# Conditions under which the sync queue reloads the FFN weight staging buffer between steps

A Trainium2 kernel in raw Bass, reviewed for correctness before it was run.

## The reference

~~~python
import numpy as np
import jax
import jax.numpy as jnp
def _softmax(x, axis=-1):
    return jax.nn.softmax(x, axis=axis)
def _gelu(x):
    return jax.nn.gelu(x, approximate=True)
def _silu(x):
    return jax.nn.silu(x)
def _sigmoid(x):
    return jax.nn.sigmoid(x)
def _layernorm(x, axis=-1, eps=1e-05):
    m = jnp.mean(x, axis=axis, keepdims=True)
    v = jnp.var(x, axis=axis, keepdims=True)
    return (x - m) / jnp.sqrt(v + eps)
def _scatter_add(tgt, idx, src, axis=0):
    return tgt.at[idx].add(src)
def _segment_sum(src, seg, n):
    return jax.ops.segment_sum(src, seg, n)
kernel_name = 'mk_macaron_d1_jaxref_r8_652b7c'
def setup_inputs(seed: int=0):
    np.random.seed(seed)
    _w = jnp.asarray
    def _L0_attn_setup():
        import jax, jax.numpy as jnp
        import numpy as np
        import math
        B, S, DM = (1, 256, 512)
        H, HKV, HD = (32, 8, 128)
        EPS = 1e-06
        NEG_INF = -1e+30
        def _alibi_slopes(n_heads: int) -> np.ndarray:
            start = 2 ** (-2 ** (-(math.log2(n_heads) - 3)))
            return np.array([start * start ** i for i in range(n_heads)], dtype=np.float32)
        def _rmsnorm(t, w):
            tf = t.astype(jnp.float32)
            inv = jax.lax.rsqrt(jnp.mean(tf * tf, axis=-1, keepdims=True) + EPS)
            return (tf * inv * w).astype(t.dtype)
        key = jax.random.key(seed)
        ks = jax.random.split(key, 5)
        std = 0.02
        return {'x': jax.random.normal(ks[0], (B, S, DM), dtype=jnp.float32), 'Wq': jax.random.normal(ks[1], (H * HD, DM), dtype=jnp.float32) * std, 'Wk': jax.random.normal(ks[2], (HKV * HD, DM), dtype=jnp.float32) * std, 'Wv': jax.random.normal(ks[3], (HKV * HD, DM), dtype=jnp.float32) * std, 'Wo': jax.random.normal(ks[4], (H * HD, DM), dtype=jnp.float32).T * (std / math.sqrt(2 * 32)), 'q_norm_w': jnp.ones((HD,), dtype=jnp.float32), 'k_norm_w': jnp.ones((HD,), dtype=jnp.float32)}
    _L0_attn_in = _L0_attn_setup()
    def _L0_ffn_setup():
        import jax, jax.numpy as jnp
        import numpy as np
        B, S, H, I, R = (4, 32, 512, 1792, 4)
        def _anemll_linear(x, w, su, sv):
            w_eff = w * (su @ sv)
            return jnp.einsum('bsh,oh->bso', x, w_eff)
        key = jax.random.key(seed)
        ks = jax.random.split(key, 10)
        sd = 0.02
        return {'x': jax.random.normal(ks[0], (B, S, H), dtype=jnp.float32), 'gate_w': jax.random.normal(ks[1], (I, H), dtype=jnp.float32) * sd, 'gate_su': jax.random.normal(ks[2], (I, R), dtype=jnp.float32) * 0.5, 'gate_sv': jax.random.normal(ks[3], (R, H), dtype=jnp.float32) * 0.5, 'up_w': jax.random.normal(ks[4], (I, H), dtype=jnp.float32) * sd, 'up_su': jax.random.normal(ks[5], (I, R), dtype=jnp.float32) * 0.5, 'up_sv': jax.random.normal(ks[6], (R, H), dtype=jnp.float32) * 0.5, 'down_w': jax.random.normal(ks[7], (H, I), dtype=jnp.float32) * sd, 'down_su': jax.random.normal(ks[8], (H, R), dtype=jnp.float32) * 0.5, 'down_sv': jax.random.normal(ks[9], (R, I), dtype=jnp.float32) * 0.5}
    _L0_ffn_in = _L0_ffn_setup()
    _d = {'L0_attn_x': _L0_attn_in['x'], 'L0_attn_Wq': _L0_attn_in['Wq'], 'L0_attn_Wk': _L0_attn_in['Wk'], 'L0_attn_Wv': _L0_attn_in['Wv'], 'L0_attn_Wo': _L0_attn_in['Wo'], 'L0_attn_q_norm_w': _L0_attn_in['q_norm_w'], 'L0_attn_k_norm_w': _L0_attn_in['k_norm_w'], 'L0_ffn_gate_w': _L0_ffn_in['gate_w'], 'L0_ffn_gate_su': _L0_ffn_in['gate_su'], 'L0_ffn_gate_sv': _L0_ffn_in['gate_sv'], 'L0_ffn_up_w': _L0_ffn_in['up_w'], 'L0_ffn_up_su': _L0_ffn_in['up_su'], 'L0_ffn_up_sv': _L0_ffn_in['up_sv'], 'L0_ffn_down_w': _L0_ffn_in['down_w'], 'L0_ffn_down_su': _L0_ffn_in['down_su'], 'L0_ffn_down_sv': _L0_ffn_in['down_sv']}
    _x0 = _d['L0_attn_x']
    _d['L0_attn_x'] = jax.random.normal(jax.random.fold_in(jax.random.key(seed), 1), (2, 512, 512), dtype=_x0.dtype)
    del _x0
    return _d
def reference(L0_attn_x, L0_attn_Wq, L0_attn_Wk, L0_attn_Wv, L0_attn_Wo, L0_attn_q_norm_w, L0_attn_k_norm_w, L0_ffn_gate_w, L0_ffn_gate_su, L0_ffn_gate_sv, L0_ffn_up_w, L0_ffn_up_su, L0_ffn_up_sv, L0_ffn_down_w, L0_ffn_down_su, L0_ffn_down_sv):
    def _L0_attn_ref(x, Wq, Wk, Wv, Wo, q_norm_w, k_norm_w):
        import jax, jax.numpy as jnp
        import numpy as np
        import math
        B, S, DM = (1, 256, 512)
        H, HKV, HD = (32, 8, 128)
        EPS = 1e-06
        NEG_INF = -1e+30
        def _alibi_slopes(n_heads: int) -> np.ndarray:
            start = 2 ** (-2 ** (-(math.log2(n_heads) - 3)))
            return np.array([start * start ** i for i in range(n_heads)], dtype=np.float32)
        def _rmsnorm(t, w):
            tf = t.astype(jnp.float32)
            inv = jax.lax.rsqrt(jnp.mean(tf * tf, axis=-1, keepdims=True) + EPS)
            return (tf * inv * w).astype(t.dtype)
        b, s, _ = x.shape
        G = H // HKV
        q = (x @ Wq.T).reshape(b, s, H, HD).transpose(0, 2, 1, 3)
        k = (x @ Wk.T).reshape(b, s, HKV, HD).transpose(0, 2, 1, 3)
        v = (x @ Wv.T).reshape(b, s, HKV, HD).transpose(0, 2, 1, 3)
        q = _rmsnorm(q, q_norm_w)
        k = _rmsnorm(k, k_norm_w)
        qg = q.reshape(b, HKV, G, s, HD)
        scores = jnp.einsum('bkgqd,bksd->bkgqs', qg, k) / math.sqrt(HD)
        slopes = jnp.asarray(_alibi_slopes(H)).reshape(HKV, G)
        pos = jnp.arange(s, dtype=jnp.float32)
        rel = pos[None, :] - pos[:, None]
        bias = jnp.where(rel > 0, NEG_INF, slopes[:, :, None, None] * rel)
        attn = jax.nn.softmax(scores + bias[None], axis=-1)
        out = jnp.einsum('bkgqs,bksd->bkgqd', attn, v)
        out = out.reshape(b, H, s, HD).transpose(0, 2, 1, 3).reshape(b, s, H * HD)
        return out @ Wo.T
    def _L0_ffn_ref(x, gate_w, gate_su, gate_sv, up_w, up_su, up_sv, down_w, down_su, down_sv):
        import jax, jax.numpy as jnp
        import numpy as np
        B, S, H, I, R = (4, 32, 512, 1792, 4)
        def _anemll_linear(x, w, su, sv):
            w_eff = w * (su @ sv)
            return jnp.einsum('bsh,oh->bso', x, w_eff)
        a = _anemll_linear(x, gate_w, gate_su, gate_sv)
        b = _anemll_linear(x, up_w, up_su, up_sv)
        d = jax.nn.silu(a) * b
        return _anemll_linear(d, down_w, down_su, down_sv)
    x = L0_attn_x
    x = x + 0.5 * _L0_ffn_ref(_layernorm(x, axis=-1), L0_ffn_gate_w, L0_ffn_gate_su, L0_ffn_gate_sv, L0_ffn_up_w, L0_ffn_up_su, L0_ffn_up_sv, L0_ffn_down_w, L0_ffn_down_su, L0_ffn_down_sv)
    x = x + _L0_attn_ref(_layernorm(x, axis=-1), L0_attn_Wq, L0_attn_Wk, L0_attn_Wv, L0_attn_Wo, L0_attn_q_norm_w, L0_attn_k_norm_w)
    x = x + 0.5 * _L0_ffn_ref(_layernorm(x, axis=-1), L0_ffn_gate_w, L0_ffn_gate_su, L0_ffn_gate_sv, L0_ffn_up_w, L0_ffn_up_su, L0_ffn_up_sv, L0_ffn_down_w, L0_ffn_down_su, L0_ffn_down_sv)
    return x
_drawn_inputs = setup_inputs
def setup_inputs(seed=0):
    import zlib
    import numpy as np
    out = dict(_drawn_inputs(seed))
    spreads = {'L0_attn_q_norm_w': (1.0, 0.2), 'L0_attn_k_norm_w': (1.0, 0.2)}
    factors = {}
    for name, (base, spread) in spreads.items():
        noise = np.random.default_rng([zlib.crc32(name.encode()), seed]).standard_normal(out[name].shape)
        drawn = base * np.exp(spread * noise) if base else spread * noise
        out[name] = jnp.asarray(drawn.astype(out[name].dtype))
    for name, factor in factors.items():
        out[name] = (out[name] * factor).astype(out[name].dtype)
    return out
~~~

## The kernel before

This version failed with a data race:

~~~text
RaceCondition: Single-core race (core 0)
READ(raw_late) without proper synchronization with prior op WRITE(raw_late) that updates w_in_gu0 to 160, but this READ only waited on w_in_gu0 >= 144. The prior op is SDMA packets on HWDGE queue of SP (qSPDynamicHW) engines 0,1,2,3,4,5,6,7,8,9,10,11,12,13,14,15 (#92 on engine 0).
Prior Instruction I-16453 :  SP DMACopy wait:S[w_out_gu0]>=48 out=[dt.float32@raw_late_set:[[3072, 128], [1, 1024]]] in=[dt.float32@scaled_set+786432:[[3072, 128], [1, 1024]]] queue=qSPDynamicHW mode=Copy oob_is_err=True cce_op=AluOpType.bypass single_packet=False ant_dge_precooked=True  update:S[w_in_gu0]+=16
Current Instruction I-11364 : ACT TensorCopy wait:S[full5]>=130 out=[dt.float32r@w_h_late_set:[[3072, 128], [1, 512]]] in=[dt.float32@raw_late_set:[[3072, 128], [1, 512]]]  update:S[ffn_hi]++1
~~~

Parts that the change does not touch are left out, as marked.

~~~python
import itertools
from collections import namedtuple
from contextlib import ExitStack
import numpy as np
import concourse.bass as bass
from concourse import mybir
F32, F32R, I32 = mybir.dt.float32, mybir.dt.float32r, mybir.dt.int32
ALU = mybir.AluOpType
ACT = mybir.ActivationFunctionType
AX = mybir.AxisListType
P = 128
BANKS = 8
B, S, DM = 2, 512, 512
KC = DM // P
TB = S // P
H, HKV, HD = 32, 8, 128
G = H // HKV
QW = G * HD
QKW = QW + HD
QKVW = QKW + HD
FI = 1792
R = 4
CH = 2
STACK = 2 * 4 * R
STEPS = FI // P // CH
KINDS = ("gu0", "gu1", "down")
NK = len(KINDS)
LN_EPS, RMS_EPS = 1e-5, 1e-6
MASKED = -1e30
NEWTONS = 3
ROOT_MAGIC = 1597463007.0
SLOPE0 = 2 ** -(2 ** -(np.log2(H) - 3))
assert abs(SLOPE0 ** G - 0.5) < 1e-12
COLS = dict(gu0=2 * DM, gu1=2 * DM, down=CH * DM)
START = dict(gu0=0, gu1=2 * DM, down=4 * DM)
FFN_W = 4 * DM + CH * DM
BLOCK = 2 * 2 * P
assert FFN_W == KC * QKVW and G * DM <= FFN_W
SEVEN = {1: ("a11", "b11", "y"), 2: ("a12", "b21", "x"), 6: ("s2", "t2", "y"), 5: ("s1", "t1", "z"),
         7: ("s3", "t3", "y"), 4: ("a22", "t4", "y"), 3: ("s4", "b22", "z")}
Y_BANKS, Z_BANKS = range(0, 2), range(2, 4)
PLAIN = (0, STEPS - 1), (0,)
A = ("a11", "a12", "a21", "a22")
MIXES = ("t1", "t2", "t3", "t4")
GATED = ((0, 0), (1, 1), (1, 0), (0, 1))
UNITS = HKV * B * TB
LEAD = 4
CHUNKS = KC + 2
AHEAD = CHUNKS - KC
Result = namedtuple("Result", "bank nth")
def build(nc, scaled, x, ffn_w, ffn_fac, ffn_fix, factor_lo, w_qkv, w_o, norm_w, out):
# ... lines 52 to 54 left out
    with ExitStack() as ctx:
        def sb(name, shape, dt=F32, stack=ctx):
            return stack.enter_context(nc.sbuf_tensor(name, [P, *shape], dt))
        def semaphore(name):
            return ctx.enter_context(nc.semaphore(name))
        full = [semaphore(f"full{i}") for i in range(BANKS)]
        evac = [semaphore(f"evac{i}") for i in range(BANKS)]
        banks = [ctx.enter_context(nc.psum_tensor(f"bank{i}", [P, 512], F32)) for i in range(BANKS)]
        x_in = [semaphore(f"x_in{t}") for t in range(B * TB)]
        fix_in, norm_in, x_out = semaphore("fix_in"), semaphore("norm_in"), semaphore("x_out")
        w_in = {k: semaphore(f"w_in_{k}") for k in (*KINDS, "qkv", "o")}
        w_out = {k: semaphore(f"w_out_{k}") for k in KINDS}
        fac_in = {k: semaphore(f"fac_in_{k}") for k in KINDS}
        fix_hi, fac_hi, ffn_hi, qkv_hi, o_hi = (semaphore(f"{n}_hi") for n in ("fix", "fac", "ffn", "qkv", "o"))
        xn_hi, d_hi_done, kT_hi_done, qT_hi_done, probT_hi_done, oT_hi_done = (
            semaphore(f"{n}_hi_done") for n in ("xn", "d", "kT", "qT", "probT", "oT"))
        rows_copied, v_hi_done, exp_done, prob_done = (semaphore(n) for n in ("rows_copied", "v_hi_done", "exp_done", "prob_done"))
        fix_lo, fac_lo, ffn_lo, qkv_lo, o_lo = (semaphore(f"{n}_lo") for n in ("fix", "fac", "ffn", "qkv", "o"))
        xn_pool_done = semaphore("xn_pool_done")
        squares_done, rows_normed, bias_done, q_scale_done, ident_done, zeroed = (
            semaphore(n) for n in ("squares_done", "rows_normed", "bias_done", "q_scale_done", "ident_done", "zeroed"))
        weights_mixed, whole_done = semaphore("weights_mixed"), semaphore("whole_done")
        mix_done, mix_hi_done, mix_lo_done, silu_done, product_done = (
            semaphore(n) for n in ("mix_done", "mix_hi_done", "mix_lo_done", "silu_done", "product_done"))
        xn_done, d_done, sums_done, root_done, ln_root_done, inverse_done, own = (
            semaphore(n) for n in ("xn_done", "d_done", "sums_done", "root_done", "ln_root_done", "inverse_done", "own"))
# ... lines 81 to 86 left out
        ROOTS = 2 * (G + 1)
# ... lines 88 to 96 left out
        LEFT, RIGHT = lo_rows[:, 0:1], lo_rows[:, 1:2]
# ... lines 98 to 150 left out
        SCALES = [(0, kind) for kind in KINDS] + [(1, kind) for kind in KINDS] + [(2, "gu0"), (2, "gu1")]
# ... lines 152 to 154 left out
        SPLITS = []
# ... lines 156 to 186 left out
        XN_DVE = [(L, b, t) for L, b in ((0, 0), (0, 1), (1, 0), (1, 1), (2, 1)) for t in range(TB)]
        XN_POOL = [(2, 0, t) for t in range(TB)]
        LN_ORDER = [(0, 0, 0), (0, 1, 0), (1, 0, 0), (1, 1, 0), (2, 0, 0), (2, 1, 0)]
        MIX_ORDER = (0, 2, 1, 3)
# ... lines 191 to 453 left out
        def scalar_program():
# ... lines 455 to 679 left out
            def slot(n):
                g, at = divmod(n, B * TB)
                soon = G if unit(n)[2] == 0 or n + LEAD < UNITS else G // 2 if unit(n)[2] == 1 else G - 1
                exponentials(n, range(soon))
                if n:
# ... lines 685 to 732 left out
        def vector_program():
# ... lines 734 to 767 left out
            def normalize(L, b, blocks=range(TB)):
                dve.wait_ge(ln_root_done, LN_ORDER.index((L, b, blocks[0])) + 1)
                for t in blocks:
                    if L or b:
                        r = results["xn", L if b else L - 1, 1 - b, t]
                        dve.wait_ge(full[r.bank], r.nth)
# ... lines 774 to 1039 left out
            turn_normed(0, 0)
            scale_weights(0, "gu1")
            scale_weights(0, "down")
            for t in range(TB, B * TB):
                dve.wait_ge(x_in[t], 16)
                statistics(t)
            normal_roots(0, 1)
            ffn_first(0)
            ffn_second(0)
            for s in range(2, STEPS - 1):
                ffn_step(0, s)
            ffn_last(0)
            from_ffn_to_attention()
            for n in range(UNITS):
                slot(n)
            weigh_values(UNITS - 1)
            project_out(UNITS - 1)
            output_statistics(UNITS - 2)
            output_statistics(UNITS - 1)
            normal_roots(2, 1)
            ffn_first(1)
            ffn_second(1)
            for s in range(2, STEPS - 0):
                ffn_step(1, s)
            ffn_last(1)
        def pool_program():
            def rest(lo, raw, hi):
                return pool.tensor_tensor(lo, raw, hi.bitcast(F32), ALU.subtract)
            def stack_factors(s, kind):
                pool.wait_ge(fac_hi, SCALES.index((s, kind)) + 1)
                rest(fac[kind], fac_raw[kind], fac[kind]).then_inc(fac_lo, 1)
            def split(p, s, *blocks):
                for block in blocks:
                    raw, h, l = place(p, block)
                    pool.wait_ge(ffn_hi, split_nth(p, s, block) + 1)
                    rest(l, raw, h).then_inc(ffn_lo, 1)
            def mix_weights(p, s, first=True, second=True):
                if p == 0:
                    r = results["scale", s, "gu1", 1]
                    pool.wait_ge(evac[r.bank], r.nth)
                else:
                    pool.wait_ge(w_in["gu0"], 16 * (STEPS + s + 1))
                    pool.wait_ge(w_in["gu1"], 16 * (STEPS + s + 1))
                    if s == 1:
                        r = results["out", UNITS - 1]
                        pool.wait_ge(full[r.bank], r.nth)
                if s > 1:
                    pool.wait_ge(ffn_lo, split_nth(p, s - 1, "s4") + 1)
                a11, a12, a21, a22, s1, s2, s3, s4 = (place(p, block)[0] for block in (*A, "s1", "s2", "s3", "s4"))
                before = 4 * sevens(p, s) - 4
                if first:
                    pool.tensor_tensor(s1, a21, a22, ALU.add).then_inc(weights_mixed, 1)
                    pool.wait_ge(weights_mixed, before + 1)
                    pool.tensor_tensor(s2, s1, a11, ALU.subtract).then_inc(weights_mixed, 1)
                if second:
                    pool.tensor_tensor(s3, a11, a21, ALU.subtract).then_inc(weights_mixed, 1)
                    pool.wait_ge(weights_mixed, before + 2)
                    pool.tensor_tensor(s4, a12, s2, ALU.subtract).then_inc(weights_mixed, 1)
            def whole_tokens(p):
                r = results["xn", 2 * p, 0, TB - 1]
                pool.wait_ge(evac[r.bank], r.nth)
                r = results["xn", 2 * p, 1, TB - 1]
                pool.wait_ge(full[r.bank], r.nth)
                for k in (0, 2):
                    pool.tensor_tensor(whole[0][:, k:k + 2, :], xnT_hi[:, k:k + 2, 0:S].bitcast(F32), xnT_lo[:, k:k + 2, 0:S].bitcast(F32),
                                       ALU.add).then_inc(whole_done, 1)
            def normalize(L, b):
                pool.wait_ge(ln_root_done, LN_ORDER.index((L, b, 0)) + 1)
                for t in range(TB):
                    r = results["xn", L - 1, 1, t]
                    pool.wait_ge(full[r.bank], r.nth)
                    pool.tensor_scalar(xn[:, t, :], xr[:, b * TB + t, :], mv[:, b * TB + t, 0:1], ln_root[:, t:t + 1],
                                       ALU.subtract, ALU.mult).then_inc(xn_pool_done, 1)
            def split_qkv(g, chunks):
                for k in chunks:
                    at = (g * KC + k) % CHUNKS
                    pool.wait_ge(qkv_hi, g * KC + k + 1)
                    rest(qkv_l[at], qkv_raw[:, k, :], qkv_h[at]).then_inc(qkv_lo, 1)
            def split_o(g, chunks):
                for k in chunks:
                    pool.wait_ge(o_hi, g * G + k + 1)
                    rest(o_l[:, k, :], o_raw[:, k, :], o_h[:, k, :]).then_inc(o_lo, 1)
            def square_rows(n):
                pool.wait_ge(rows_copied, n + 1)
                if n >= 2:
                    pool.wait_ge(sums_done, n - 1)
                row = rows[:, n % LEAD, :, :]
                pool.tensor_tensor(square[:, n % 2, :, :], row, row, ALU.mult).then_inc(squares_done, 1)
            def norm_rows(n):
                pool.wait_ge(root_done, n // 2 + 1)
                row = rows[:, n % LEAD, :, :]
                by = row_root[:, n % 2, :].unsqueeze(2).to_broadcast([P, G + 1, HD])
                pool.tensor_tensor(row, row, by, ALU.mult).then_inc(rows_normed, 1)
            def slot(n):
                g, at = divmod(n, B * TB)
                if at == 1:
                    split_o(g, range(G))
                if n + 2 < UNITS:
                    norm_rows(n + 2)
                if n + LEAD < UNITS:
                    square_rows(n + LEAD)
                elif n < UNITS - 1:
                    if n == UNITS - 3:
                        normalize(2, 0)
                    split(1, 0, *(("a11", "a12"), ("a21", "a22"), ("d0", "d1"))[n + LEAD - UNITS])
                if g < HKV - 1 and at == LEAD - 2:
                    split_qkv(g + 1, range(AHEAD))
                if g < HKV - 1 and at == LEAD - 1:
                    split_qkv(g + 1, range(AHEAD, KC))
            def stack_ahead(s):
                if seven(0, s):
                    stack_factors(s + 1, "gu0")
                    stack_factors(s + 1, "gu1")
                stack_factors(s, "down")
            def ffn(p):
                if p == 0:
                    for kind in KINDS:
                        stack_factors(1, kind)
                else:
                    mix_weights(p, 1)
                whole_tokens(p)
                split(p, 1, "a11", "a12")
                if p == 0:
                    mix_weights(p, 1, second=False)
                split(p, 1, "s1", "s2")
                if p == 0:
                    mix_weights(p, 1, first=False)
                split(p, 1, "s3", "a22", "s4", "d0", "d1")
                if p == 0:
                    stack_factors(2, "gu0")
                    stack_factors(2, "gu1")
                split(p, 2, "a11", "a12")
                if p == 0:
                    stack_ahead(2)
                mix_weights(p, 2)
                for s in range(2, STEPS):
                    after = s + 1 < STEPS
                    if not seven(p, s):
                        continue
                    split(p, s, "a22", "s2", "s1", "s3", "s4")
                    if after:
                        split(p, s + 1, "a11", "a12")
                    if after and seven(p, s + 1):
                        mix_weights(p, s + 1)
                    split(p, s, "d0", "d1")
                    if p == 0:
                        stack_ahead(s + 1)
                    if after and not seven(p, s + 1):
                        split(p, s + 1, "a21", "a22")
                if p == 0:
                    split(p, STEPS - 1, "d0", "d1")
            pool.memset(fix_all[:, :].bitcast(F32), 0.0).then_inc(zeroed, 1)
            for kind in KINDS:
                pool.memset(fac_all[kind][:, :].bitcast(F32), 0.0).then_inc(zeroed, 1)
            pool.memset(ident[:, :], 0.0).then_inc(ident_done, 1)
            pool.wait_ge(ident_done, 1)
            pool.affine_select(out=ident[:, :], in_=ident[:, :], compare_op=ALU.not_equal, fill=1.0,
                               base=0, pattern=[[-1, P]], channel_multiplier=1).then_inc(ident_done, 1)
            pool.wait_ge(fix_hi, 1)
            rest(fix[:, 0:DM], fix_raw[:, 0:DM], fix[:, 0:DM]).then_inc(fix_lo, 1)
            stack_factors(0, "gu0")
            stack_factors(0, "gu1")
            pool.wait_ge(fix_hi, 2)
            rest(fix[:, DM:2 * DM], fix_raw[:, DM:2 * DM], fix[:, DM:2 * DM]).then_inc(fix_lo, 1)
            stack_factors(0, "down")
            split(0, 0, *A, "d0", "d1")
            ffn(0)
            split_qkv(0, range(KC))
            pool.iota(distance[:, :], pattern=[[1, S]], base=-(S - P), channel_multiplier=-1).then_inc(bias_done, 1)
            pool.wait_ge(bias_done, 1)
            for h in range(G):
                pool.tensor_scalar(bias[:, h, :], distance[:, :], float(np.float32(SLOPE0 ** (h + 1))), None,
                                   ALU.mult).then_inc(bias_done, 1)
            pool.wait_ge(bias_done, 1 + G)
            for h in range(G):
                pool.affine_select(out=bias[:, h, :], in_=bias[:, h, :], compare_op=ALU.is_ge, fill=MASKED, base=S - P,
                                   pattern=[[-1, S]], channel_multiplier=1).then_inc(bias_done, 1)
            pool.wait_ge(norm_in, 16)
            pool.tensor_tensor(w_product[:, :], norm_ws[:, 0:1], norm_ws[:, 1:2], ALU.mult).then_inc(q_scale_done, 1)
            pool.wait_ge(q_scale_done, 1)
            for g in range(HKV):
                pool.tensor_scalar(q_scale[:, g:g + 1], w_product[:, :], float(HD) ** -0.5 * 2.0 ** g, None,
                                   ALU.mult).then_inc(q_scale_done, 1)
            square_rows(0)
            square_rows(1)
            norm_rows(0)
            square_rows(2)
            norm_rows(1)
            square_rows(3)
            for n in range(UNITS):
                slot(n)
            ffn(1)
        def sync_program():
            def load_factors(s, kind):
                if s:
                    sp.wait_ge(fac_lo, SCALES.index((s - 1, kind)) + 1)
                sp.dma_start(fac_raw[kind], ffn_fac[s, KINDS.index(kind)]).then_inc(fac_in[kind], 16)
            def wait_for_room(p, s, kind):
                if kind == "gu0" and seven(p, s - 1):
                    sp.wait_ge(weights_mixed, 4 * sevens(p, s - 1))
                else:
                    sp.wait_ge(ffn_lo, split_nth(p, s - 1, {"gu0": "a12", "gu1": "a22", "down": "d1"}[kind]) + 1)
            def load_ffn(s, kind):
                if s:
                    wait_for_room(0, s, kind)
                    sp.wait_ge(w_out[kind], 16 * s)
                cols = slice(START[kind], START[kind] + COLS[kind])
                sp.dma_start(early_room[0][:, cols], ffn_w[s, :, cols]).then_inc(w_in[kind], 16)
            def keep_scaled(s, kind):
                r = results["scale", s, kind, 1]
                sp.wait_ge(evac[r.bank], r.nth)
                cols = slice(START[kind], START[kind] + COLS[kind])
                sp.dma_start(scaled[s, :, cols], early_room[0][:, cols]).then_inc(w_out[kind], 16)
            def load_scaled(s, kind):
                if s:
                    wait_for_room(1, s, kind)
                sp.wait_ge(w_out[kind], 16 * (s + 1))
                cols = slice(START[kind], START[kind] + COLS[kind])
                sp.dma_start(late_room[0][:, cols], scaled[s, :, cols]).then_inc(w_in[kind], 16)
            def load_qkv(g):
                if g:
                    sp.wait_ge(o_lo, g * G)
                else:
                    r = results["product", 0, STEPS - 2, 4, 1]
                    sp.wait_ge(full[r.bank], r.nth)
                sp.dma_start(late_room[0][:, 0:KC * QKVW], w_qkv[g]).then_inc(w_in["qkv"], 16)
            def load_o(g):
                sp.wait_ge(qkv_lo, (g + 1) * KC)
                sp.dma_start(late_room[0][:, 0:G * DM], w_o[g]).then_inc(w_in["o"], 16)
            for t in range(2):
                sp.dma_start(xr[:, t, :], x_rows[t]).then_inc(x_in[t], 16)
            sp.dma_start(fix_raw, ffn_fix).then_inc(fix_in, 16)
            load_ffn(0, "gu0")
            for kind in KINDS[1:]:
                sp.dma_start(fac_raw[kind], ffn_fac[0, KINDS.index(kind)]).then_inc(fac_in[kind], 16)
            for t in range(TB):
                sp.wait_ge(x_in[t], 16)
            load_ffn(0, "gu1")
            load_ffn(0, "down")
            for t in range(TB, B * TB):
                sp.dma_start(xr[:, t, :], x_rows[t]).then_inc(x_in[t], 16)
            sp.dma_start(norm_ws[:, :], norm_w).then_inc(norm_in, 16)
            for kind in KINDS:
                load_factors(1, kind)
            for kind in KINDS:
                keep_scaled(0, kind)
            for kind in KINDS:
                load_ffn(1, kind)
            for s in range(1, STEPS - 1):
                if s == 1:
                    keep_scaled(1, "gu0")
                    keep_scaled(1, "gu1")
                    load_factors(2, "gu0")
                    load_factors(2, "gu1")
                load_ffn(s + 1, "gu0")
                load_ffn(s + 1, "gu1")
                if s == 1:
                    keep_scaled(s, "down")
                    load_ffn(s + 1, "down")
                if seven(0, s + 1):
                    load_factors(s + 2, "gu0")
                    load_factors(s + 2, "gu1")
                load_factors(s + 1, "down")
                keep_scaled(s + 1, "gu0")
                keep_scaled(s + 1, "gu1")
                if s > 1:
                    keep_scaled(s, "down")
                    load_ffn(s + 1, "down")
            load_qkv(0)
            keep_scaled(STEPS - 1, "down")
            load_o(0)
            for g in range(HKV - 1):
                load_qkv(g + 1)
                load_o(g + 1)
            sp.wait_ge(o_lo, HKV * G)
            for kind in KINDS:
                load_scaled(0, kind)
            for s in range(1, STEPS):
                load_scaled(s, "gu0")
                load_scaled(s, "gu1")
                load_scaled(s, "down")
            for b in range(B):
                for t in range(TB):
                    r = results["down", 1, STEPS - 1, b, t]
                    sp.wait_ge(evac[r.bank], r.nth)
                    sp.dma_start(out_rows[b * TB + t], xr[:, b * TB + t, :]).then_inc(x_out, 16)
            sp.wait_ge(x_out, 16 * B * TB)
        tensor_program()
        scalar_program()
        vector_program()
        pool_program()
        sync_program()
def kernel(**inputs):
    import concourse.bacc as bacc
    from concourse.bass_utils import run_bass_kernel_spmd
    a = {k.removeprefix("L0_"): np.asarray(v) for k, v in inputs.items()}
    def rows_by_chunk(wt, chunk):
        k = wt.shape[0] // P
        return wt.reshape(k, P, -1, chunk).transpose(2, 1, 0, 3).reshape(-1, P, k * chunk)
    gate, up = (rows_by_chunk(a[f"ffn_{n}_w"].T, P).reshape(STEPS, CH, P, KC, P) for n in ("gate", "up"))
    gate_up = np.concatenate([gate, up], axis=4).reshape(STEPS, CH, P, 2 * KC * P)
    down = a["ffn_down_w"].T.reshape(STEPS, CH, P, DM)
    ffn_w = np.concatenate([gate_up[:, c] for c in range(CH)] + [down[:, c] for c in range(CH)], axis=2)
    su_g, su_u = (a[f"ffn_{n}_su"].T.reshape(R, STEPS, CH, P) for n in ("gate", "up"))
    sv_d = a["ffn_down_sv"].reshape(R, STEPS, CH * P)
    half = STACK // 2
    ffn_fac = np.zeros((STEPS, CH + 1, STACK, 2 * P), np.float32)
    four = lambda t: np.tile(t, (1, half // R, 1))
    for c in range(CH):
        ffn_fac[:, c, :half, :P] = four(su_g[:, :, c].transpose(1, 0, 2))
        ffn_fac[:, c, half:, P:] = four(su_u[:, :, c].transpose(1, 0, 2))
    ffn_fac[:, CH, :half] = four(sv_d.transpose(1, 0, 2))
    ffn_fix = np.zeros((STACK, 2 * DM), np.float32)
    ffn_fix[:half, :DM], ffn_fix[half:, :DM] = (np.tile(a[f"ffn_{n}_sv"], (half // R, 1)) for n in ("gate", "up"))
    ffn_fix[:half, DM:] = np.tile(a["ffn_down_su"].T, (half // R, 1))
    place = np.arange(STACK) % half // R
    factor_lo = np.stack([place // 2, place % 2], axis=1).astype(np.float32)
    q = a["attn_Wq"].T.reshape(KC, P, HKV, QW)
    k, v = (a[f"attn_{n}"].T.reshape(KC, P, HKV, HD) for n in ("Wk", "Wv"))
    w_qkv = np.concatenate([q, k, v], axis=3).transpose(2, 1, 0, 3).reshape(HKV, P, KC * QKVW)
    w_o = a["attn_Wo"].T.reshape(HKV, G, P, DM).transpose(0, 2, 1, 3).reshape(HKV, P, G * DM)
    norm_w = np.stack([a["attn_q_norm_w"], a["attn_k_norm_w"]], axis=1)
    arrays = {"x": a["attn_x"], "ffn_w": ffn_w, "ffn_fac": ffn_fac, "ffn_fix": ffn_fix, "factor_lo": factor_lo,
              "w_qkv": w_qkv, "w_o": w_o, "norm_w": norm_w}
    arrays = {name: np.ascontiguousarray(v) for name, v in arrays.items()}
    nc = bacc.Bacc("TRN2", target_bir_lowering=False, num_devices=1)
    args = [nc.dram_tensor(name, v.shape, mybir.dt.from_np(v.dtype), kind="ExternalInput").ap() for name, v in arrays.items()]
    args.append(nc.dram_tensor("y", (B, S, DM), F32, kind="ExternalOutput").ap())
    scaled = nc.dram_tensor("scaled", (STEPS, P, FFN_W), F32, kind="Internal").ap()
    build(nc, scaled, *args)
    return run_bass_kernel_spmd(nc, [arrays], core_ids=[0]).results[0]["y"]
~~~

## The change

The sync program streams each step's gate/up and down weights into one raw staging area, and `wait_for_room` decides when the previous step's columns may be overwritten. For the first gate/up half after a seven-product step, the wait on `weights_mixed` covers the weight mixes. The change adds the wait on the low-part split of `a12` for the early steps, where the mixes can run ahead of the splits. Later steps keep the single cheaper wait, because there the Pool program splits `a11` and `a12` before it mixes.

~~~diff
--- before.py
+++ after.py
@@ -1236,9 +1236,9 @@
                 sp.dma_start(fac_raw[kind], ffn_fac[s, KINDS.index(kind)]).then_inc(fac_in[kind], 16)
             def wait_for_room(p, s, kind):
                 if kind == "gu0" and seven(p, s - 1):
                     sp.wait_ge(weights_mixed, 4 * sevens(p, s - 1))
-                else:
+                if kind != "gu0" or s - 1 <= 1:
                     sp.wait_ge(ffn_lo, split_nth(p, s - 1, {"gu0": "a12", "gu1": "a22", "down": "d1"}[kind]) + 1)
             def load_ffn(s, kind):
                 if s:
                     wait_for_room(0, s, kind)
~~~

## The check

The check is the build for the chip, then a run in the instruction-level simulator with its race detector on. The run must end, and the outputs must be finite and agree with the reference within bounds. The ways it can end:

A. it passes
B. a data race: two accesses to the same memory (SBUF, PSUM or DRAM) that nothing orders, a PSUM bank conflict among them
C. a semaphore race: a wait that different increments can meet, or an increment or clear that is not ordered with a wait and can change what the wait sees
D. deadlock or hang: instructions wait on each other for ever, whether the build finds the cycle, the simulator stops, or the run times out
E. NaN or inf turns up in an output or on the way
F. wrong values: finite, but they differ from the reference by more than the check allows
G. a read of memory that was never written or still holds another tile's data, or an access out of bounds
H. the build refuses the kernel: no space, an operand or instruction that the hardware rules do not allow, or a check of the builder such as low-precision accumulation
I. the chip stops the program with an error

## The review, before the run

**The reported race.** `STEPS` is 1792/128/2 = 7, so phase 0 leaves `w_in["gu0"]` at 112. Phase 1 steps 0, 1 and 2 raise it to 128, 144 and 160. The DMA in the message reads `scaled_set+786432`, which is 2·128·3072, so it is step 2. The ACT copy that waited for 144 is the step 1 high copy of `a11`.

In phase 1, Pool runs `mix_weights(p, 1)` and `whole_tokens(p)` before `split(p, 1, "a11", "a12")`. `weights_mixed >= 4 * sevens(1, 1)` is therefore met while ACT and Pool still have to read raw `a11` and `a12`.

**Does the new wait cover every reader of gu0 columns in step 1?**
- Mixes: still covered by `weights_mixed`, since the first `if` remains.
- Low parts: `ffn_lo >= split_nth(1, 1, "a12") + 1`. Pool handles `a11` before `a12`, so both are covered.
- High copies: each `rest` follows `pool.wait_ge(ffn_hi, split_nth(p, s, block) + 1)`. The ACT reads are thus ordered before the Pool increment, and so before the DMA.

**Branch coverage.** `PLAIN` is (0, 6) for phase 0 and (0,) for phase 1.
- gu0, s = 1: step 0 is plain, so only the `ffn_lo` wait applies, as before.
- gu0, s = 2: both waits apply.
- gu0, s = 3..6: s-1 is 2..5, which is seven-product in both phases. `weights_mixed` always applies, so no path is left without a wait.
- gu1 and down: `kind != "gu0"` keeps their old wait.

**Is `weights_mixed` alone enough for s >= 3?** Step 2 has `split(p, 2, "a11", "a12")` and then `mix_weights(p, 2)`. Step s+1 has `split(p, s + 1, "a11", "a12")` and then `mix_weights(p, s + 1)`. The fourth mix follows the splits in Pool order, and those splits waited for the ACT copies. Phase 0 uses the same ordering for its loads of steps 3..6, and the run got past it.

**gu1.** Of the mixes and splits, only the mixes read raw `a21` in a seven-product step. `a22` is split after all relevant mixes, and the DMA waits for the `a22` low part. Safe.

**Deadlock.** In phase 0, `weights_mixed >= 4` already comes after the `a12` split, so the added wait adds no new cycle.

In phase 1, the step 2 gu0 load now waits for `whole_tokens(1)` and the step 1 `a11`/`a12` splits. Those need the normalised tokens, the step 1 weights and PE progress on step 0. SP issued all step 1 loads earlier. Pool's own first wait for 160 is in `mix_weights(1, 2)`, and `split(1, 2, "a11", "a12")` before it already needs that load; both come after the awaited split.

Further on, the step 3 gu0 load needs `mix_weights(1, 2)` and the step 2 down load. The latter needs (1,1) `d1`, which Pool splits earlier. The step 3 gu1 load needs (1,2) `a22`, which Pool splits before `mix_weights(1, 3)`. No cycle found through step 6.

**Semaphore counts.** All visible increments of `ffn_lo` and `weights_mixed` come from Pool. `before = 4 * sevens(p, s) - 4` matches four increments per seven-product step. SP already waits on `ffn_lo` for the other kinds, and `split_nth(p, 1, "a12")` is already used by Pool.

**DMA completion.** The Trainium skill's DMA page warns that two transfers in flight on one semaphore can meet the earlier wait. Here the step s+1 load is ordered after the step s consumers, so 144 and 160 cannot be confused.

**Values, shapes, memory.** No arithmetic, address, dtype or allocation changes. Raw contents are now stable during the split, which removes a source of wrong values.

**Least trust.** The earlier run stopped around phase 1 step 1, so steps 2..6, including the seven-product last step that phase 0 does not have, were never simulated. `whole_tokens(1)` may not have been reached either. The omitted ACT, DVE and PE code for that stretch cannot be read here. A second race there is the main remaining risk.

A 70%, B 15%, C 3%, D 4%, E 1%, F 4%, G 1%, H 1%, I 1%.

Forecast: A

## The result

The version passed the check. It also gave the right result on a Trainium2 chip.

## Why

**What the earlier failure fixes.** `STEPS` is 1792/128/2 = 7, so the phase 0 loads leave `w_in["gu0"]` at 112. Phase 1 steps 0, 1 and 2 raise it to 128, 144 and 160. The DMA in the race message starts at `scaled_set+786432`, which is 2·128·3072, so it is the phase 1 load of step 2. The ACT copy had waited for 144, so it reads the data of step 1. It reads 512 columns from the start of `raw_late`, inside the 1024 columns that the load overwrites.

**Why one wait was not enough there.** The mixes and the splits both read raw `a11` and `a12`, because `mix_weights` takes `place(p, block)[0]` and `split` subtracts from `raw`. In phase 1 the Pool program runs `mix_weights(p, 1)`, then `whole_tokens(p)`, then `split(p, 1, "a11", "a12")`. All four `weights_mixed` increments of step 1 can arrive before the high copies of these blocks are made. The old branch waited only for `weights_mixed`, so nothing held the load back from the ACT copy.

**What orders it now.** For gu0 at s = 2, s - 1 is 1, so both tests hold. `sp.wait_ge(weights_mixed, 4 * sevens(p, s - 1))` covers the mixes. `sp.wait_ge(ffn_lo, split_nth(p, s - 1, ...) + 1)` covers the split of `a12`, which Pool reaches after `a11`. Each split first waits for `ffn_hi`, so the ACT copies finish before the increment that releases the load.

**Steps 3 to 6.** Here `weights_mixed` is still the only wait that `wait_for_room` makes for gu0. It is enough because Pool runs `split(p, 2, "a11", "a12")` before `mix_weights(p, 2)`, and `split(p, s + 1, "a11", "a12")` before `mix_weights(p, s + 1)`. The fourth mix of a step therefore comes after that step's splits of these blocks.

**Phase 0 and step 0.** In phase 0 step 1, both calls of `mix_weights(p, 1, ...)` follow the `a11` and `a12` splits, so the added wait is redundant there. The load of step 1 follows a plain step, and it keeps the `ffn_lo` wait it had under the old `else`.

**No cycle.** SP issues all three step 1 loads of phase 1 before the gu0 load of step 2. Pool waits for 144 in `mix_weights(p, 1)`, then makes the awaited split, and only afterwards needs 160. Within Pool, the load that waits is thus needed only by code that follows the split it waits for. The ACT copies of step 2 need it too, and their order is left out.

**Small slips that would break it (not run, except where noted).**
- Testing only `kind != "gu0"` would leave the gu0 load of step 1 with no room wait, and step 0's blocks could be overwritten in use.
- Waiting only on `ffn_lo` for every step could free the columns while the mixes `s2`, `s3` and `s4` still read raw `a11` and `a12`, in phase 0 in steps 1 and 2 and in phase 1 in step 2.
- Keeping the `else` is the earlier run: it raced.

**What is not settled.** The bodies of `split_nth`, `sevens`, `place` and the ACT order are left out. That their numbers match the Pool order rests on the pass, not on reading. No run shows whether the added wait at s = 2 could be narrowed to phase 1.

## On a chip

This version also ran on a Trainium2 chip and gave the right result, but one correct run does not prove the order under every timing. The ordering argument rests on the code's waits; for `w_in_gu0`, which many loads share, the Trainium skill's page "DMA: Bandwidth & Descriptors" says that two transfers in flight on one semaphore can satisfy the earlier wait too soon, and here each reload after step 0 of a phase waits for the previous step's consumers.

## The review in hindsight

The forecast was right. The deciding step was to place the failing load by number (`scaled_set+786432` is step 2, 144 is step 1) and then to read the Pool order of phase 1, where `mix_weights(p, 1)` precedes `split(p, 1, "a11", "a12")`. That showed why `weights_mixed` could be met early.

The second useful step was asking whether `weights_mixed` alone suffices for s >= 3, and answering it from the order of `split(p, s + 1, "a11", "a12")` and `mix_weights(p, s + 1)`. The deadlock check followed the Pool and SP orders through step 3 with named loads.

The doubt about phase 1 steps that the earlier run never reached was fair, since the ACT, DVE and PE code for them is left out. The pass closed it.

## What to carry to other kernels

When a buffer has two kinds of reader, a reload must be ordered after both, and a wait on one reader's semaphore covers the other reader only where program order or a further wait makes that other reader finish before the awaited increment. Check that order for each phase and for the first steps separately: here a single early step ran the mixes before the splits of `a11` and `a12`, and the reported race is in that step. After adding a wait, walk the waiting queue and the engine that signals it side by side, and confirm that the signal comes before that engine first needs the delayed load.
